# A change to a kernel

A Trainium2 kernel in Tile. Each change is traced through the code before it is run; then its result is given, and at the end why.

## The inputs

From the reference program:

~~~python
kernel_name = 'mk_decoder_postln_d2_seqx_r8_086ed8'
~~~

The reference program's inputs, by name, type and shape:

~~~text
x: float32 [32, 56, 128]
ctx_1024: float32 [32, 1500, 128]
L0_attn_wq: float32 [128, 128]
L0_attn_bq: float32 [128]
L0_attn_wk: float32 [128, 128]
L0_attn_bk: float32 [128]
L0_attn_wv: float32 [128, 128]
L0_attn_bv: float32 [128]
L0_attn_wo: float32 [128, 128]
L0_attn_bo: float32 [128]
L0_xattn_Wk: float32 [128, 128]
L0_xattn_Wv: float32 [128, 128]
L0_xattn_bv: float32 [128]
L0_xattn_Wq: float32 [128, 128]
L0_xattn_bq: float32 [128]
L0_xattn_Wo: float32 [128, 128]
L0_xattn_bo: float32 [128]
L0_ffn_w_up: float32 [8, 512, 128]
L0_ffn_w_down: float32 [8, 128, 512]
L0_ffn_b_up: float32 [8, 512]
L0_ffn_b_down: float32 [8, 128]
L0_ffn_w_router: float32 [8, 128]
L1_attn_ln_g: float32 [128]
L1_attn_ln_b: float32 [128]
L1_attn_mix_w: float32 [128, 1, 3]
L1_attn_mix_b: float32 [128]
L1_attn_Wi: float32 [128, 128]
L1_attn_bi: float32 [128]
L1_attn_Wsin: float32 [128, 32]
L1_attn_bsin: float32 [32]
L1_attn_Wd: float32 [128, 32]
L1_attn_bd: float32 [32]
L1_attn_Wsel: float32 [128, 32]
L1_attn_bsel: float32 [32]
L1_attn_Wso: float32 [32, 128]
L1_attn_bso: float32 [128]
L1_attn_Wg: float32 [128, 128]
L1_attn_bg: float32 [128]
L1_attn_Wout: float32 [128, 128]
L1_attn_bout: float32 [128]
L1_xattn_ln_gamma: float32 [128]
L1_xattn_ln_beta: float32 [128]
L1_xattn_w_q: float32 [128, 1024]
L1_xattn_w_kv: float32 [128, 2048]
L1_xattn_w_out: float32 [1024, 128]
L1_xattn_b_out: float32 [128]
L1_xattn_gate: float32 [1]
L1_ffn_shared_gate: float32 [256, 128]
L1_ffn_shared_up: float32 [256, 128]
L1_ffn_shared_down: float32 [128, 256]
L1_ffn_gate_w: float32 [8, 128, 256]
L1_ffn_up_w: float32 [8, 128, 256]
L1_ffn_down_w: float32 [8, 256, 128]
L1_ffn_router_w: float32 [8, 128]
L1_ffn_routing_bias: float32 [8]
~~~

## The kernel

This version passes the check below. Parts that the changes do not touch are left out, as marked.

~~~python
import math
from contextlib import ExitStack
import concourse.bass as bass
import concourse.tile as tile
from concourse import mybir
from concourse.masks import make_identity
from concourse._compat import with_exitstack
F32 = mybir.dt.float32
AF = mybir.ActivationFunctionType
ALU = mybir.AluOpType
AX = mybir.AxisListType
B, S, D, SK = 32, 56, 128, 1500
TP = 2 * S
NPAIR = B // 2
NJ = 2
G = 2 * NJ
T = NJ * TP
GROUPS = [[0], [1]] + [[p, p + 1] for p in range(2, NPAIR, 2)]
NG = len(GROUPS)
H0, DH0, WIN = 16, 8, 32
H1, DH1 = 16, 64
E = 8
U0, U1 = 512, 256
SD = 32
PK, CK = 125, 12
PSPLIT = 112
NS, CS = 3, 4
EPS = 1e-5
NEG = -1.0e30
SQ = [
    "wq0", "wk0", "wv0", "wo0", "xq0", "xk0", "xv0", "xo0", "wi1", "wg1", "wout1",
]
C_SIN = len(SQ) * D
C_DEC = C_SIN + SD
C_SEL = C_DEC + SD
C_R0 = C_SEL + SD
C_R1 = C_R0 + E
N_SQ = C_R1 + E
VEC = [
# ... lines 40 to 42 left out
C_BUP = len(VEC)
N_VEC = C_BUP + E * U0 // D
SVEC = ["bsin1", "bdec1", "bsel1"]
ROW = ["bo0", "xbo0", "bout1", "xbo1"]
C_RB = len(ROW) * D
C_GATE = C_RB + E
N_ROW = C_GATE + 1
CYCLE = 1 / 2400
MATMUL_MIN, TRANSPOSE = 0.23, 0.145
PRE_US, POST_US, PAIR_US = 67.0, 31.0, 80.5
PROJECT_US = 3.6
BLOCKS = ((0, 512), (512, 384))
# ... lines 55 to 74 left out
):
    nc = tc.nc
    PSUM = bass.MemoryType.PSUM
    P = 128
    NQ = H1 * S
    const = ctx.enter_context(tc.tile_pool(name="const", bufs=1))
    p_s = ctx.enter_context(tc.tile_pool(name="p_s", bufs=3, space=PSUM))
    p_v = ctx.enter_context(tc.tile_pool(name="p_v", bufs=2, space=PSUM))
    p_t = ctx.enter_context(tc.tile_pool(name="p_t", bufs=1, space=PSUM))
    p_f = ctx.enter_context(tc.tile_pool(name="p_f", bufs=2, space=PSUM))
    dram = ctx.enter_context(tc.tile_pool(name="dram", bufs=1, space=bass.MemoryType.DRAM))
    place = {"aside": None}
    def bank(pool, tag):
        if pool is p_f and place["aside"]:
            pool, tag = p_s, "s"
        return pool.tile([P, 512], F32, tag=tag, name=tag)
    class Aside:
        def __init__(self, parts, thread):
            self.parts, self.thread = [[t, 0] for t in parts], thread
            self.slots, self.turn = {}, {}
        def tile(self, shape, tag, bufs):
            n = math.prod(shape[1:])
            if tag not in self.slots:
                self.slots[tag], self.turn[tag] = [], 0
                for _ in range(bufs):
                    part = next(p for p in self.parts if p[1] + n <= p[0].shape[1])
                    assert part is not self.parts[-1] or self.thread.over
                    self.slots[tag].append(part[0][:, part[1] : part[1] + n])
                    part[1] += n
            t = self.slots[tag][self.turn[tag]]
            self.turn[tag] = (self.turn[tag] + 1) % len(self.slots[tag])
            t = t[: shape[0]]
            if len(shape) == 3:
                t = t.rearrange("p (a b) -> p a b", a=shape[1])
            return t
    class Shelf:
        def __init__(self, name, bufs):
            self.pool, self.bufs = ctx.enter_context(tc.tile_pool(name=name, bufs=bufs)), bufs
        def tile(self, shape, dtype, tag, name, bufs=None):
            if place["aside"]:
                return place["aside"].tile(shape, tag, bufs or self.bufs)
            return self.pool.tile(shape, dtype, tag=tag, name=name, bufs=bufs or self.bufs)
    clock = {"pe": 0.0}
    def mm(ps, lhsT, rhs, start=True, stop=True):
        nc.tensor.matmul(ps, lhsT=lhsT, rhs=rhs, start=start, stop=stop)
        n = math.prod(rhs.shape[1:])
        k, m = lhsT.shape[0], math.prod(lhsT.shape[1:])
        part = 0.5 if k <= 32 else 0.25 if m <= 32 else 0.5 if m <= 64 else 1.0
        clock["pe"] += part * max(4 * n * CYCLE + 0.016, MATMUL_MIN)
    def tr(ps, in_):
        k = in_.shape[0]
        nc.tensor.transpose(ps, in_, ident[:k, :k])
        clock["pe"] += TRANSPOSE
    ident = const.tile([P, P], F32, name="ident")
    make_identity(nc, ident)
    sq = const.tile([P, N_SQ], F32, name="sq")
    nc.sync.dma_start(sq[:, : 4 * D], sq_w[:, : 4 * D])
    vec = const.tile([P, N_VEC], F32, name="vec")
    nc.sync.dma_start(vec, vecs)
    row = const.tile([P, N_ROW], F32, name="row")
    nc.sync.dma_start(row, rows.to_broadcast([P, N_ROW]))
    svec = const.tile([SD, len(SVEC)], F32, name="svec")
    nc.sync.dma_start(svec, svecs)
    wso = const.tile([SD, D], F32, name="wso")
    nc.sync.dma_start(wso, wso1)
    bdn = const.tile([E, D], F32, name="bdn")
    nc.sync.dma_start(bdn, bdn0)
    w_sh = const.tile([P, 3 * U1], F32, name="w_sh")
    m1 = const.tile([P, H1, D], F32, name="m1")
    n1 = const.tile([P, H1, D], F32, name="n1")
    cxN = [const.tile([P, CK, D + 1], F32, name=f"cxN{i}") for i in range(2)]
    amN = [const.tile([PK, CK, D + 1], F32, name=f"amN{i}") for i in range(2)]
    amT = const.tile([P, CK // 2, PK, 2], F32, name="amT")
    for t in cxN:
        nc.vector.memset(t[P - 32 :], 0.0)
    for t in (*cxN, *amN):
        nc.gpsimd.memset(t[:, :, D : D + 1], 1.0)
    memT = [dram.tile([32, D // 32, CK * PK], F32, tag=f"memT{b}", name=f"memT{b}") for b in range(B)]
    qo = [const.tile([P, 2, NQ], F32, name=f"qo{i}") for i in range(3)]
    qpad0 = const.tile([P, G, 64], F32, name="qpad")
    nc.gpsimd.memset(qpad0, 0.0)
    hp0 = const.tile([P, G, S + 2], F32, name="hp")
    nc.gpsimd.memset(hp0, 0.0)
    def load_context(t, b):
        rows_of = mem[b].rearrange("(p c) d -> p c d", p=PK)
        for lo, hi in ((0, PSPLIT), (PSPLIT, PK)):
            nc.sync.dma_start(t[lo:hi, :, :D], rows_of[lo:hi])
    def sqw(name):
        i = SQ.index(name)
        return sq[:, i * D : (i + 1) * D]
    def vcol(name):
        i = VEC.index(name)
        return vec[:, i : i + 1]
    def rowb(name):
        i = ROW.index(name)
        return row[:TP, i * D : (i + 1) * D]
    hmask = const.tile([P, H0], F32, name="hmask")
    nc.gpsimd.memset(hmask, 1.0)
    nc.gpsimd.affine_select(
        out=hmask, in_=hmask, compare_op=ALU.is_ge, fill=0.0, base=0,
        pattern=[[-DH0, H0]], channel_multiplier=1,
    )
    nc.gpsimd.affine_select(
        out=hmask, in_=hmask, compare_op=ALU.is_ge, fill=0.0, base=DH0 - 1,
        pattern=[[DH0, H0]], channel_multiplier=-1,
    )
    hmask4 = const.tile([P, 4], F32, name="hmask4")
    nc.vector.tensor_reduce(hmask4, hmask.rearrange("p (g r) -> p r g", g=4), AX.X, ALU.max)
    vmask = const.tile([P, 4, 32], F32, name="vmask")
    nc.gpsimd.memset(vmask, 1.0)
    for base, sign, op in ((0, 1, ALU.is_ge), (DH0 - 1, -1, ALU.is_ge)):
        nc.gpsimd.affine_select(
            out=vmask, in_=vmask, compare_op=op, fill=0.0, base=base,
            pattern=[[-sign * DH0, 4], [sign, 32]], channel_multiplier=0,
        )
    wmask = const.tile([TP, TP], F32, name="wmask")
    nc.gpsimd.memset(wmask, 0.0)
    for base, step, mult in ((WIN, -1, 1), (WIN, 1, -1)):
        nc.gpsimd.affine_select(
            out=wmask, in_=wmask, compare_op=ALU.is_ge, fill=NEG, base=base,
            pattern=[[step, TP]], channel_multiplier=mult,
        )
    nc.gpsimd.affine_select(
        out=wmask[:, :S], in_=wmask[:, :S], compare_op=ALU.is_ge, fill=NEG,
        base=S - 1, pattern=[[0, S]], channel_multiplier=-1,
    )
    nc.gpsimd.affine_select(
        out=wmask[:, S:], in_=wmask[:, S:], compare_op=ALU.is_ge, fill=NEG,
        base=-S, pattern=[[0, S]], channel_multiplier=1,
    )
    eid = const.tile([TP, NJ, E], F32, name="eid")
    nc.gpsimd.iota(
        eid, pattern=[[0, NJ], [1, E]], base=0, channel_multiplier=0,
        allow_small_or_imprecise_dtypes=True,
    )
    eid_far = const.tile([TP, NJ, E], F32, name="eid_far")
    nc.gpsimd.tensor_scalar(eid_far, eid, float(E), None, ALU.add)
    mhalf = const.tile([P, 1], F32, name="mhalf")
    nc.gpsimd.memset(mhalf, -0.5)
    tgate = const.tile([P, 1], F32, name="tgate")
    nc.scalar.activation(tgate, row[:, C_GATE : C_GATE + 1], AF.Tanh)
    gbias = const.tile([TP, D], F32, name="gbias")
    nc.gpsimd.tensor_scalar(gbias, rowb("xbo1"), tgate[:TP], None, ALU.mult)
    hbg = const.tile([P, 1], F32, name="hbg")
    nc.gpsimd.tensor_scalar(hbg, vcol("bg1"), 0.5, None, ALU.mult)
    hsv = const.tile([SD, len(SVEC)], F32, name="hsv")
    nc.gpsimd.tensor_scalar(hsv, svec, 0.5, None, ALU.mult)
    hwso = const.tile([SD, D], F32, name="hwso")
    nc.gpsimd.tensor_scalar(hwso, wso, 0.5, None, ALU.mult)
    def fold_heads(hw):
        for dst, a, b, sc in ((m1, 0, 1, DH1**-0.5), (n1, 2, 3, 1.0)):
            for q in range(2):
                for par in range(2):
                    ps = bank(p_v, "v")
                    r0 = par * DH1
                    for i in range(4):
                        mm(
                            ps[:, i * D : (i + 1) * D],
                            hw[r0 : r0 + DH1, a, 4 * q + i, :],
                            hw[r0 : r0 + DH1, b, 4 * q + i, :],
                        )
                    nc.vector.tensor_scalar_mul(
                        dst[:, 8 * q + par : 8 * q + 8 : 2, :],
                        ps.rearrange("p (h d) -> p h d", h=4), sc,
                    )
                    yield
    sbig = ctx.enter_context(tc.tile_pool(name="sbig", bufs=1))
    mid = Shelf("mid", 1)
    work = Shelf("work", 2)
    tiny = Shelf("tiny", 4)
    wst = ctx.enter_context(tc.tile_pool(name="wst", bufs=2))
    def here(tile, tag):
        return place["aside"].tile(tile.shape, tag, 1) if place["aside"] else tile
    def contexts_0():
        return amN if place["aside"] else cxN
    def wide_tile(tag, n=T, bufs=1):
        return work.tile([P, T], F32, tag=tag, name=tag, bufs=bufs)[:, :n]
    def tok_tile(tag, bufs=2):
        return work.tile([TP, D], F32, tag=tag, name=tag, bufs=bufs)
    def big_tile(i):
        return mid.tile([P, H0 * TP], F32, tag=f"big{i}", name=f"big{i}")
    def hidden_tile():
        return mid.tile([P, U0 // D, T], F32, tag="hT", name="hT", bufs=2)
    def pair(t, j):
        return t[:, j * TP : (j + 1) * TP]
    def linear(lhsT, rhs, n, m=P):
        ps = bank(p_f, "f")
        mm(ps[:m, :n], lhsT, rhs)
        return ps[:m, :n]
    def affine(out, in_, bias, scale=1.0):
        nc.scalar.activation(out, in_, AF.Identity, bias=bias, scale=scale)
    def transposed(tiles):
        ps = bank(p_f, "f")
        for j, t in enumerate(tiles):
            tr(pair(ps, j), t)
        return ps[:, : len(tiles) * TP]
    def to_features(tiles, tag):
        t = wide_tile(tag)[:, : len(tiles) * TP]
        nc.vector.tensor_copy(t, transposed(tiles))
        return t
    def moments(r):
        st = tiny.tile([TP, 6], F32, tag="st", name="st")
        nc.vector.bn_stats(st, r)
        mv = tiny.tile([TP, 2], F32, tag="mv", name="mv")
        nc.vector.bn_aggr(mv, st)
        return mv
    def scaled(r, mv, mul, add, tag, bufs=2):
        rs = tiny.tile([TP, 1], F32, tag="rs", name="rs")
        nc.gpsimd.tensor_scalar(rs, mv[:, 1:2], mul, add, ALU.mult, ALU.add)
        nc.gpsimd.tensor_tensor(rs, rs, mhalf[:TP], ALU.pow)
        y = tok_tile(tag, bufs)
        nc.vector.tensor_scalar(y, r, mv[:, 0:1], rs, ALU.subtract, ALU.mult)
        return y
    def normalize(r, tag, bufs=2):
        return scaled(r, moments(r), 1.0, EPS, tag, bufs)
    def normalize_twice(r, tag, bufs=2):
        mv = moments(r)
        h = scaled(r, mv, 1.0 + EPS, EPS * EPS, "h")
        return scaled(r, mv, 1.0, EPS, tag, bufs), h
    def plus(a, b, tag="r"):
        r = tok_tile(tag)
        nc.vector.tensor_tensor(r, a, b, ALU.add)
        return r
    def ahead(a, b, tag="res", bufs=2):
        r = tok_tile(tag, bufs)
        nc.gpsimd.tensor_tensor(r, a, b, ALU.add)
        return r
    obias = const.tile([TP, D], F32, name="obias")
    nc.vector.tensor_tensor(
        obias, linear(vcol("bv0").to_broadcast([P, TP]), sqw("wo0"), D, TP), rowb("bo0"), ALU.add
    )
    HOP, NORM, LOAD, TURN = 2.5, 6.0, 14.0, 10.0
    def self_attention(xs):
        nj, nt = len(xs), len(xs) * TP
        xT = to_features(xs, "xT")
        res = [ahead(t, obias) for t in xs]
        yield HOP
        qT, kT, oT = wide_tile("qT0", nt), wide_tile("kT0", nt), wide_tile("oT0", nt)
        affine(qT, linear(sqw("wq0"), xT, nt), vcol("bq0"))
        yield 0
        affine(kT, linear(sqw("wk0"), xT, nt), vcol("bk0"))
        yield 0
        vs, kbs = [], []
        for j in range(nj):
            v = hidden_tile().rearrange("p u t -> p (u t)")[:TP, : H0 * 32]
            v = v.rearrange("p (h f) -> p h f", h=H0)
            nc.vector.tensor_tensor(
                v.rearrange("p (i r) f -> p i r f", i=4),
                linear(pair(xT, j), sqw("wv0"), D, TP)
                .rearrange("p (i f) -> p i f", i=4).unsqueeze(2).to_broadcast([TP, 4, 4, 32]),
                vmask[:TP].unsqueeze(1).to_broadcast([TP, 4, 4, 32]),
                ALU.mult,
            )
            kb = mid.tile([P, 4, TP], F32, tag="kb", name="kb", bufs=2)
            nc.gpsimd.tensor_tensor(
                kb,
                pair(kT, j).unsqueeze(1).to_broadcast([P, 4, TP]),
                hmask4.unsqueeze(2).to_broadcast([P, 4, TP]),
                ALU.mult,
            )
            vs.append(v)
            kbs.append(kb)
            yield HOP
        w = 4 * TP
        for j in range(nj):
            s = big_tile(0)[:TP]
            s3 = s.rearrange("p (h k) -> p h k", h=H0)
            mx = tiny.tile([TP, H0], F32, tag="mx16", name="mx16")
            for i0 in (0, 2):
                pss = []
                for i in (i0, i0 + 1):
                    r = slice(32 * i, 32 * i + 32)
# ... lines 347 to 349 left out
                for i, ps in zip((i0, i0 + 1), pss):
# ... lines 351 to 358 left out
                    nc.vector.tensor_reduce(mx[:, c], s3[:, c, :], AX.X, ALU.max)
                    nc.gpsimd.tensor_tensor(
                        s3[:, c, :], s3[:, c, :],
                        mx[:, c].unsqueeze(2).to_broadcast([TP, 4, TP]), ALU.subtract,
                    )
                    nc.scalar.activation(
                        s[:, i * w : (i + 1) * w], s[:, i * w : (i + 1) * w], AF.Exp
                    )
                yield 0
            yield 2.5
            st = big_tile(1)[:TP]
            st3 = st.rearrange("p (h q) -> p h q", h=H0)
            for i in range(4):
                ps = bank(p_f, "f")
                for h in range(4):
                    tr(ps[:TP, h * TP : (h + 1) * TP], s3[:, 4 * i + h, :])
                nc.scalar.copy(st[:, i * w : (i + 1) * w], ps[:TP, :w])
                yield 0
            yield HOP
            pz = bank(p_f, "f")
            for r in range(4):
                for i in range(4):
                    mm(
                        pz[32 * i : 32 * i + 32, :TP], vmask[:TP, r, :], st3[:, 4 * i + r, :],
                        start=(r == 0), stop=(r == 3),
                    )
            po = bank(p_f, "f")
            for r in range(4):
                for i in range(4):
                    mm(
                        po[32 * i : 32 * i + 32, :TP], vs[j][:, 4 * i + r, :],
                        st3[:, 4 * i + r, :], start=(r == 0), stop=(r == 3),
                    )
            rz = work.tile([P, TP], F32, tag="o0", name="o0", bufs=1)
            nc.vector.reciprocal(rz, pz[:, :TP])
            nc.vector.tensor_tensor(pair(oT, j), po[:, :TP], rz, ALU.mult)
            yield HOP
        ys = []
        for j in range(nj):
            ys.append(normalize(plus(linear(pair(oT, j), sqw("wo0"), D, TP), res[j]), "y"))
            yield 0
        yield NORM
        return ys
    def load_x0(pp):
        cxN = contexts_0()
        for i in range(2):
            b = 2 * pp + i
            load_context(cxN[i], b)
    def load_turned(t, b):
        for f in range(D // 32):
            nc.sync.dma_start(t[32 * f : 32 * f + 32], memT[b][:, f])
    def turned(t, b, i):
        big = big_tile(i)
        u = big[:, : CK * P].rearrange("p (f g i r) -> p r g f i", f=D // 32, g=CK // 2, r=2)
        for r in range(2):
            nc.vector.transpose(
                u[:, r], t[:, r::2, :D].rearrange("p g (f j) -> p g f j", j=32)
            )
        u = big[:, : CK * P].rearrange("p (h n) -> p h n", n=64)
        rows_of = memT[b].rearrange("j f (g n) -> j (f g) n", g=CK // 2)
        for k in range(P // 32):
            n = 2 * min(32, PK - 32 * k)
            nc.sync.dma_start(
                rows_of[:, :, 64 * k : 64 * k + n], u[32 * k : 32 * k + 32, :, :n]
            )
        load_turned(big[:, : PK * CK], b)
        return big
    def turned_at_once(t, b, i):
        big = big_tile(i)
        u = big[:, : PK * CK]
        u4 = u.rearrange("p (g k r) -> p g r k", g=CK // 2, r=2)
        for k in range(NS):
            ps = bank(p_f, "f")
            for c in range(CS):
                tr(ps[:, c * PK : (c + 1) * PK], t[:PK, k * CS + c, :D])
            copy = nc.vector.tensor_copy if k == 1 else nc.scalar.copy
            copy(
                u4[:, 2 * k : 2 * k + 2],
                ps[:, : CS * PK].rearrange("p (g r k) -> p g r k", g=2, r=2),
            )
            yield 0
        for f in range(D // 32):
            nc.sync.dma_start(memT[b][:, f], u[32 * f : 32 * f + 32])
        return big
    def cross_attention_0(xs, g):
        nj, nt, nb = len(xs), len(xs) * TP, 2 * len(xs)
        cxN, qpad = contexts_0(), here(qpad0, "qpad")[:, :nb]
        xT = to_features(xs, "xT")
        res = [ahead(t, rowb("xbo0")) for t in xs]
        yield HOP
        qp, oT, vT = wide_tile("qT0", nt), wide_tile("oT0", nt), wide_tile("kT0", nt)
        affine(qp, linear(sqw("xq0"), xT, nt), vcol("xbq0"))
        yield HOP
        nc.scalar.mul(
            qpad[:, :, :S],
            linear(sqw("xk0"), qp, nt).rearrange("p (b s) -> p b s", b=nb),
            1.0 / math.sqrt(D),
        )
        for p in range(nj):
            cxT = []
            for i in range(2):
                b = 2 * GROUPS[g][p] + i
                if g > 1:
                    cxT.append(turned(cxN[i], b, i))
                else:
                    cxT.append((yield from turned_at_once(cxN[i], b, i)))
            yield TURN if g > 1 else 0.4
            pr = cxT[0][:, : PK * CK]
            w = CS * PK
            mx = tiny.tile([P, NS], F32, tag="mx", name="mx")
            for k in range(NS):
                ps = bank(p_f, "f")
                for i in range(2):
                    mm(
                        ps[64 * i : 64 * i + 64, :w], qpad[:, 2 * p + i, :],
                        cxT[i][:, k * w : (k + 1) * w],
                    )
                nc.scalar.copy(pr[:, k * w : (k + 1) * w], ps[:, :w])
                nc.vector.tensor_reduce(
                    mx[:, k : k + 1], pr[:, k * w : (k + 1) * w], AX.X, ALU.max
                )
                yield 0
            nm = tiny.tile([P, 1], F32, tag="nm", name="nm")
            nc.vector.tensor_reduce(nm, mx, AX.X, ALU.max, negate=True)
            for k in range(NS):
                nc.scalar.activation(
                    pr[:, k * w : (k + 1) * w], pr[:, k * w : (k + 1) * w], AF.Exp, bias=nm
                )
            yield 5.0
            pt = cxT[1][:PK, : CK * P].rearrange("p (c q) -> p c q", c=CK)
            for k in range(NS):
                ps = bank(p_f, "f")
                for c in range(CS):
                    lo = (k * CS + c) // 2 * 2 * PK + c % 2
                    tr(ps[:PK, c * P : (c + 1) * P], pr[:, lo : lo + 2 * PK - 1 : 2])
                copy = nc.scalar.copy if k == 1 else nc.vector.tensor_copy
                copy(
                    pt[:, k * CS : (k + 1) * CS, :],
                    ps[:PK].rearrange("p (c q) -> p c q", c=CS),
                )
                yield 0
            yield 0.8
            po = bank(p_f, "f")
            for c in range(CK):
                for i in range(2):
                    mm(
                        po[64 * i : 64 * i + 64, : D + 1], pt[:, c, 64 * i : 64 * i + 64],
                        cxN[i][:PK, c, :], start=(c == 0), stop=(c == CK - 1),
                    )
            rz = tiny.tile([P, 1], F32, tag="rz", name="rz")
            nc.vector.reciprocal(rz, po[:, D : D + 1])
            o = work.tile([P, D], F32, tag="ao0", name="ao0")
# ... lines 511 to 521 left out
            )
            yield LOAD if p + 1 < nj else HOP
        affine(vT, linear(sqw("xv0"), oT, nt), vcol("xbv0"))
        yield HOP
        ys = []
        for j in range(nj):
            ys.append(normalize(plus(linear(pair(vT, j), sqw("xo0"), D, TP), res[j]), "y"))
            yield 0
        yield NORM
        return ys
    def top2(lg):
        nj = lg.shape[1]
        def col(tag):
            return tiny.tile([TP, nj], F32, tag=tag, name=tag, bufs=2)
        def all_(tag):
            return tiny.tile([TP, nj, E], F32, tag=tag, name=tag, bufs=2)
        def wide_of(c):
            return c.unsqueeze(2).to_broadcast([TP, nj, E])
# ... lines 540 to 556 left out
    def mix(picks, weights):
        nj = weights[0].shape[1]
        w = tiny.tile([TP, nj, E], F32, tag="wmix", name="wmix", bufs=2)
        t = tiny.tile([TP, nj, E], F32, tag="wtmp", name="wtmp", bufs=2)
        for dst, (_, hot), p in zip((w, t), picks, weights):
            nc.vector.tensor_tensor(dst, hot, p.unsqueeze(2).to_broadcast([TP, nj, E]), ALU.mult)
        nc.vector.tensor_tensor(w, w, t, ALU.add)
        return w
    def router(xT, c0, nj=NJ):
        ps = bank(p_f, "f")
        for j in range(nj):
            mm(ps[:TP, j * E : (j + 1) * E], pair(xT, j), sq[:, c0 : c0 + E])
        return ps[:TP, : nj * E].rearrange("p (j e) -> p j e", j=nj)
    def down(hT, w, nu, j):
        ps = bank(p_f, "f")
        for u in range(nu):
            mm(
                ps[:TP, :D], pair(hT[:, u, :], j), w[:, u * D : (u + 1) * D],
                start=(u == 0), stop=(u == nu - 1),
            )
        return ps[:TP, :D]
    def experts_0(xs):
        nj, nt = len(xs), len(xs) * TP
        nu = U0 // D
        def weights(e):
            wu = wst.tile([P, U0], F32, tag="w0", name="wu0", bufs=4)
            nc.sync.dma_start(wu, wup0[:, e * U0 : (e + 1) * U0])
            wd = wst.tile([P, U0], F32, tag="w0", name="wd0", bufs=4)
            nc.sync.dma_start(wd, wdn0[:, e * U0 : (e + 1) * U0])
            return wu, wd
        ws = weights(0)
        xT = to_features(xs, "xT")
        yield HOP
        lg = tiny.tile([TP, nj, E], F32, tag="lg", name="lg", bufs=2)
        nc.vector.tensor_copy(lg, router(xT, C_R0, nj))
        picks = top2(lg)
        p1 = tiny.tile([TP, nj], F32, tag="p1", name="p1", bufs=2)
        p2 = tiny.tile([TP, nj], F32, tag="p2", name="p2", bufs=2)
# ... lines 595 to 603 left out
        for e in range(E + 1):
            last = (ws, hT)
            if e < E:
# ... lines 607 to 611 left out
                for u in range(nu):
                    nc.scalar.activation(
                        hT[:, u, :], linear(ws[0][:, u * D : (u + 1) * D], xT, nt), AF.Gelu,
                        bias=vec[:, C_BUP + e * nu + u : C_BUP + e * nu + u + 1],
                    )
                    yield 0
            if e == 0:
                wT = work.tile([E, T], F32, tag="wT", name="wT", bufs=1)[:, :nt]
# ... lines 620 to 624 left out
                for j in range(nj):
                    acc.append(plus(linear(pair(wT, j), bdn, D, TP), xs[j], "acc"))
            else:
                for j in range(nj):
                    nc.vector.scalar_tensor_tensor(
# ... lines 630 to 634 left out
    def recurrent_mixer(both):
        nj, nt, nb = len(both), len(both) * TP, 2 * len(both)
        hp = hp0[:, :nb]
        res, hs = [], [h for _, h in both]
        for t, _ in both:
            r = tok_tile("res")
            nc.vector.scalar_tensor_tensor(r, t, 2.0, rowb("bout1"), ALU.mult, ALU.add)
            res.append(r)
        yield NORM
        affine(
            hp[:, :, 1 : S + 1], transposed(hs).rearrange("p (b s) -> p b s", b=nb),
            vcol("lnb1"), vcol("lng1"),
        )
        mT = wide_tile("xT", nt)
        m3 = mT.rearrange("p (b s) -> p b s", b=nb)
        nc.vector.tensor_scalar(
            m3, hp[:, :, 0:S], vcol("mw0"), vcol("mixb1"), ALU.mult, ALU.add
# ... lines 652 to 658 left out
        def state_in(c0, scale, bias, i):
            t = small[:, i * nt : (i + 1) * nt]
            nc.scalar.activation(
                t, linear(sq[:, c0 : c0 + SD], mT, nt, SD), AF.Tanh, bias=bias[:, i : i + 1],
                scale=scale,
            )
            return t
# ... lines 666 to 671 left out
        u, g = wide_tile("kT0", nt), wide_tile("qT0", nt)
        nc.scalar.activation(u, linear(sqw("wi1"), mT, nt), AF.Tanh, bias=vcol("bi1"))
        new = small[:, 3 * nt : 4 * nt]
        nc.vector.tensor_scalar(new, dec, -0.5, 0.5, ALU.mult, ALU.add)
        nc.vector.tensor_tensor(new, new, xst, ALU.mult)
        nc.vector.tensor_scalar(dec, dec, 0.5, 0.5, ALU.mult, ALU.add)
        nc.vector.memset(dec.rearrange("p (b s) -> p b s", b=nb)[:, :, 0:1], 0.0)
        sta = xst
        nc.vector.tensor_tensor_scan(sta, dec, new, 0.0, ALU.mult, ALU.add)
        nc.vector.scalar_tensor_tensor(sta, sel, 1.0, sta, ALU.add, ALU.mult)
        yield 0
        nc.scalar.activation(g, linear(sqw("wg1"), mT, nt), AF.Tanh, bias=hbg, scale=0.5)
        yield 2.5
        z = wide_tile("oT0", nt)
        nc.vector.scalar_tensor_tensor(
            z, linear(hwso, sta, nt), vcol("bso1"), u, ALU.add, ALU.subtract
        )
        nc.vector.scalar_tensor_tensor(z, g, 1.0, z, ALU.add, ALU.mult)
# ... lines 690 to 692 left out
        for j in range(nj):
            ys.append(
                normalize_twice(plus(linear(pair(z, j), sqw("wout1"), D, TP), res[j]), "y")
            )
            yield 0
# ... lines 698 to 700 left out
    def query_input(both, g):
        nt = len(both) * TP
        for pp, (t, _) in zip(GROUPS[g], both):
            res1[pp] = ahead(t, gbias, "res1", 4)
        hs = [h for _, h in both]
        xT = wide_tile("xT", nt)
        affine(xT, transposed(hs), vcol("xb1"), vcol("xg1"))
        return xT
    def queries_1(xT, g):
        pairs = GROUPS[g]
        nt, nb = len(pairs) * TP, 2 * len(pairs)
        while not projected(pairs[-1] - 3):
            yield None
        for i in range(H1 // 2):
            ps = bank(p_f, "f")
            for k in range(2):
                mm(ps[:, k * nt : (k + 1) * nt], m1[:, 2 * i + k, :], xT)
            src = ps[:, : 2 * nt].rearrange("p (h b s) -> p b h s", h=2, b=nb)
            for j, pp in enumerate(pairs):
                dst = qo[pp % 3][:, :, 2 * i * S : (2 * i + 2) * S]
                copy = nc.scalar.copy if j else nc.vector.tensor_copy
                copy(
                    dst.rearrange("p b (h s) -> p b h s", h=2),
                    src[:, 2 * j : 2 * j + 2],
                )
            yield 0.5
    done = set()
    def projected(pp):
        return pp < 0 or pp in done
    def experts_1(xs):
        nu, nj = U1 // D, len(xs)
        n = nj * TP
        def weights(e):
            t = wst.tile([P, 3 * U1], F32, tag="w1", name="w1", bufs=3)
            for i, w in enumerate((gate1, up1, down1)):
                nc.sync.dma_start(t[:, i * U1 : (i + 1) * U1], w[:, e * U1 : (e + 1) * U1])
            return t
        xT = to_features(xs, "pxT")
        yield HOP
        lg = tiny.tile([TP, nj, E], F32, tag="lg", name="lg", bufs=2)
# ... lines 741 to 748 left out
        p1 = tiny.tile([TP, nj], F32, tag="p1", name="p1", bufs=2)
        p2 = tiny.tile([TP, nj], F32, tag="p2", name="p2", bufs=2)
# ... lines 751 to 759 left out
        for e in range(E + 2):
            last = (ws, hT)
            if e <= E:
# ... lines 763 to 766 left out
                hT = mid.tile([P, nu, T], F32, tag="h1", name="h1", bufs=2)[:, :, :n]
# ... lines 768 to 772 left out
                th = mid.tile([P, nu * T], F32, tag="th", name="th")[:, : nu * n]
# ... lines 774 to 799 left out
    def load_x(g):
        xs = []
        for pp in GROUPS[g]:
            t = tok_tile("xin", 4)
            nc.sync.dma_start(t, x[pp * TP : (pp + 1) * TP, :])
            xs.append(t)
        return xs
    xin = {}
    def behind_experts(acc, g):
        xs = yield from recurrent_mixer([normalize_twice(a, "y") for a in acc])
        xT = query_input(xs, g)
        yield HOP
        yield from queries_1(xT, g)
    def pre(g):
        if g == 1:
            yield from behind_experts(early.pop("acc"), 1)
            return
        xs = xin.pop(g)
        if g + 1 < NG:
            xin[g + 1] = load_x(g + 1)
        xs = yield from self_attention(xs)
        xs = yield from cross_attention_0(xs, g)
        acc = yield from experts_0(xs)
        yield NORM
        yield from behind_experts(acc, g)
    early = {}
    def opening(g):
        xs = load_x(g)
        load_x0(GROUPS[g][0])
        yield 0
        xs = yield from self_attention(xs)
        xs = yield from cross_attention_0(xs, g)
        if g == 0:
            load_attended_T(0)
            acc = yield from experts_0(xs)
            early["weights"] = True
            yield from behind_experts(acc, g)
            return
        load_attended(0)
        while "weights" not in early:
            yield None
        acc = yield from experts_0(xs)
        while not leader.over:
            yield None
        place["aside"] = None
        early["acc"] = []
        for a in acc:
            t = tok_tile("acc")
            nc.gpsimd.tensor_copy(t, a)
            early["acc"].append(t)
    attended = set()
    def post(k):
        xs, t0 = [], k * T
        for pp in (2 * k, 2 * k + 1):
# ... lines 854 to 857 left out
            for h in range(H1):
                mm(
                    ps[:, :TP], n1[:, h, :], qo[pp % 3][:, :, h * S : (h + 1) * S],
                    start=(h == 0), stop=(h == H1 - 1),
                )
            yT = work.tile([P, TP], F32, tag="yT", name="yT")
# ... lines 864 to 876 left out
            for y in (yield from experts_1(xs)):
                nc.sync.dma_start(out[t0 : t0 + TP, :], y)
                t0 += TP
            xs = []
    def attention():
# ... lines 882 to 885 left out
        for i in range(len(blocks) + 2):
            cur = None
            if i < len(blocks):
# ... lines 889 to 892 left out
                s = sbig.tile([P, CK, n], F32, tag=f"s{n}", name=f"s{n}")[:PK]
                m = mid.tile([P, 2, 512], F32, tag="m", name="m")[:PK, :, :n]
                qT = qo[(b // 2) % 3][:, b % 2, q0 : q0 + n]
                cur = (b, q0, n, s)
                for c in range(CK):
                    ps = bank(p_s, "s")
                    mm(ps[:PK, :n], amT[:, c // 2, :, c % 2], qT)
                    nc.scalar.copy(s[:, c, :], ps[:PK, :n])
                    if c % 2 == 1 and c > 1:
                        a = s[:, 0:2, :] if c == 3 else m
                        nc.vector.tensor_tensor(m, a, s[:, c - 1 : c + 1, :], ALU.max)
                    if c % 2 == 0 and tail:
                        tail.pop(0)()
                    if c == 9 and old is not None:
                        outputs(old)
                        old = None
                    if c % 2:
                        yield 0
                nc.vector.tensor_tensor(m[:, 0, :], m[:, 0, :], m[:, 1, :], ALU.max)
                if q0 and b + 1 < B:
                    load_attended_T(b + 1)
            elif old is not None:
                outputs(old)
                old = None
            for f in tail:
                f()
            tail = []
            os = []
            nt = prev[2] // P if prev else 0
            for t in range(max(nt, 2)):
                if t < nt:
                    po = values(prev, t)
                    for k in range(3):
                        next(po)
                        if t == 1 and k == 1 and cur:
                            nb = spread(cur, nm)
                            tail = probabilities(cur, nb)
                            for f in tail[:1]:
                                f()
                            tail = tail[1:]
                        yield 0
                    os.append(next(po))
                elif t == 1 and cur:
                    yield 1.0
                    nb = spread(cur, nm)
                    tail = probabilities(cur, nb)
                if t == 0 and cur:
                    if not nt:
                        yield 1.0
                    nm = maxima(cur, m)
                if t >= 2 and tail:
                    tail.pop(0)()
            if prev:
                old = (prev, os)
            if cur and cur[1] == 0 and cur[0] + 1 < B:
                load_attended(cur[0] + 1)
            prev = cur
    def load_attended(b):
        load_context(amN[b % 2], b)
    def load_attended_T(b):
        load_turned(amT.rearrange("p g k r -> p (g k r)"), b)
    def maxima(blk, m):
        nt = blk[2] // P
        ps = bank(p_t, "t")
        for t in range(nt):
            tr(ps[:, t * PK : (t + 1) * PK], m[:, 0, t * P : (t + 1) * P])
        nm = tiny.tile([P, 4], F32, tag="nm1", name="nm1", bufs=2)
        nc.vector.tensor_reduce(
            nm[:, :nt], ps[:, : nt * PK].rearrange("p (t k) -> p t k", t=nt), AX.X, ALU.max,
            negate=True,
        )
        return nm
    def spread(blk, nm):
        n = blk[2]
        ps = bank(p_t, "t")
        for t in range(n // P):
            tr(ps[:PK, t * P : (t + 1) * P], nm[:, t : t + 1].to_broadcast([P, PK]))
        nb = mid.tile([PK, 512], F32, tag="nb", name="nb")[:, :n]
        nc.scalar.copy(nb, ps[:PK, :n])
        return nb
    def probabilities(blk, nb):
        _, _, n, s = blk
        def part(k):
            c = s[:, 3 * k : 3 * k + 3, :]
            nc.vector.tensor_tensor(
                c, c, nb.unsqueeze(1).to_broadcast([PK, 3, n]), ALU.add
            )
            nc.scalar.activation(c, c, AF.Exp)
        return [lambda k=k: part(k) for k in range(4)]
    def values(blk, t):
        b, _, _, s = blk
        po = bank(p_v, "v")
        for c in range(CK):
            mm(
                po[:, : D + 1], s[:, c, t * P : (t + 1) * P], amN[b % 2][:PK, c, :],
                start=(c == 0), stop=(c == CK - 1),
            )
            if c % 4 == 3:
                yield
        rz = tiny.tile([P, 1], F32, tag="rz1", name="rz1")
        nc.vector.reciprocal(rz, po[:, D : D + 1])
        o = work.tile([P, D], F32, tag="ao", name="ao", bufs=5)
        nc.scalar.activation(o, po[:, :D], AF.Copy, scale=rz)
        yield o
    def outputs(old):
        (b, q0, n, _), os = old
        ps = bank(p_t, "t")
        for t, o in enumerate(os):
            tr(ps[:, t * P : (t + 1) * P], o)
        nc.vector.tensor_copy(qo[(b // 2) % 3][:, b % 2, q0 : q0 + n], ps[:, :n])
        if q0 and b % 2:
            attended.add(b // 2)
    class Thread:
        def __init__(self, gen, aside=None):
            self.gen, self.spent, self.at, self.over = gen, 0.0, 0.0, False
            self.aside = aside
        def step(self):
            t0 = clock["pe"]
            place["aside"] = self.aside
            try:
                lat = next(self.gen)
            except StopIteration:
                lat, self.over = 0, True
            place["aside"] = None
            self.spent += clock["pe"] - t0
            self.at = clock["pe"] + (lat or 0)
            return lat is not None
        def drain(self, *others):
            while not self.over:
                if not self.step():
                    for o in others:
                        if not o.over:
                            o.step()
    flat = sbig.tile([P, CK, 512], F32, tag="s512", name="s512")
    flat = flat.rearrange("p c n -> p (c n)")
    room = sbig.tile([P, CK, 384], F32, tag="s384", name="s384")
    n_hw = 4 * H1 // 2 * D
    hw = flat[:, :n_hw].rearrange("p (a i d) -> p a i d", a=4, i=H1 // 2)
    spare = mid.tile([P, 2, 512], F32, tag="m", name="m")
    folding = Thread(fold_heads(hw))
    aside = Aside([
        spare.rearrange("p c n -> p (c n)"), qo[2].rearrange("p b n -> p (b n)"),
        flat[:, n_hw:], room.rearrange("p c n -> p (c n)"), flat[:, :n_hw],
    ], folding)
    for lo, hi in ((4 * D, 8 * D), (8 * D, N_SQ)):
        nc.sync.dma_start(sq[:, lo:hi], sq_w[:, lo:hi])
    leader, follower = Thread(opening(0)), Thread(opening(1), aside)
    leader.step()
    follower.step()
    nc.sync.dma_start(hw, heads1)
    nc.sync.dma_start(w_sh, shared1)
    place["aside"] = aside
    nc.gpsimd.memset(here(qpad0, "qpad"), 0.0)
    place["aside"] = None
    n = 0
    while not (leader.over and follower.over):
        for t, at in ((leader, 0), (folding, 12), (follower, 6)):
            if n >= at and not t.over:
                t.step()
        n += 1
    load_x0(GROUPS[2][0])
    xin[2] = load_x(2)
    pres = [Thread(pre(g)) for g in range(NG)]
    posts = [Thread(post(k)) for k in range(NPAIR // 2)]
    pres[0].over = True
    main = Thread(attention())
    def until(th, us):
        while not th.over and th.at <= clock["pe"] and th.spent < us:
            if not th.step():
                break
    def finish(th):
        while not th.over:
            if not th.step():
                for i, o in enumerate([o for o in posts if not o.over][:2]):
                    if i == 0 or o.spent < PROJECT_US:
                        o.step()
    while not main.over:
        c0, got = clock["pe"], None
        try:
            got = next(main.gen)
        except StopIteration:
            main.over = True
        main.spent += clock["pe"] - c0
        if got and isinstance(got, tuple):
            for g, pairs in enumerate(GROUPS):
                if pairs[0] <= got[1]:
                    finish(pres[g])
            continue
        at = main.spent / PAIR_US
        g = next((g for g in range(1, NG) if not pres[g].over), None)
        if g == 1:
            until(pres[1], 1e9)
        elif g is not None:
            since = 0 if g == 2 else GROUPS[g - 1][0]
            part = (at - since) / (GROUPS[g][0] - since)
            until(pres[g], PRE_US * part / 0.88)
        k = next((k for k in range(len(posts)) if not posts[k].over), None)
        if k is not None:
            due = 4.0 + max(0.0, POST_US * (at - 2 * k - 2) / 2 / 0.85)
            if k == len(posts) - 1:
# ... lines 1093 to 1102 left out
    def units(w):
        e, u, d = w.shape
        return w.reshape(e, u // D, D, d).transpose(2, 0, 1, 3).reshape(D, -1)
    def heads(w):
        return w.reshape(H1 // 2, 2 * DH1, D).transpose(1, 0, 2)
# ... lines 1108 to 1162 left out
def kernel(**inputs):
# ... lines 1164 to 1167 left out
    for name, a in _packed(inputs).items():
        arrays[f"in_{name}_dram"] = a
        args.append(nc.dram_tensor(f"in_{name}_dram", a.shape, F32, kind="ExternalInput").ap())
    args.append(nc.dram_tensor("out_0_dram", (B * S, D), F32, kind="ExternalOutput").ap())
# ... lines 1172 to 1176 left out
~~~

## The check

Each version is built for the chip and then run in the instruction-level simulator with its race detector on. The run must end, and the outputs must be finite and agree with the reference within bounds. A version can fail by a data race, a semaphore race, a deadlock, NaN or inf, wrong values, a read of memory that it has not written, or a refusal by the build. The simulator fills memory that was never written with NaN and refuses most reads of bytes that still belong to an earlier tile. Tile gives a tile its slot at its first write; tiles of one tag take their slots in the order in which the code first writes them, while other ready work may be reordered; a deadlock over slots is found when the kernel is built.

## Change 1, to the kernel above

~~~diff
--- before.py
+++ after.py
@@ -149,7 +149,7 @@
         nc.vector.memset(t[P - 32 :], 0.0)
     for t in (*cxN, *amN):
         nc.gpsimd.memset(t[:, :, D : D + 1], 1.0)
-    memT = [dram.tile([32, D // 32, CK * PK], F32, tag=f"memT{b}", name=f"memT{b}") for b in range(B)]
+    memT = [dram.tile([P, CK * PK], F32, tag=f"memT{b}", name=f"memT{b}") for b in range(B)]
     qo = [const.tile([P, 2, NQ], F32, name=f"qo{i}") for i in range(3)]
     qpad0 = const.tile([P, G, 64], F32, name="qpad")
     nc.gpsimd.memset(qpad0, 0.0)
@@ -233,9 +233,16 @@
                             hw[r0 : r0 + DH1, a, 4 * q + i, :],
                             hw[r0 : r0 + DH1, b, 4 * q + i, :],
                         )
+                    res = ps.rearrange("p (h d) -> p h d", h=4)
+                    if dst is m1:
+                        res = ps.rearrange("p (h f j) -> p h j f", h=4, j=32)
                     nc.vector.tensor_scalar_mul(
-                        dst[:, 8 * q + par : 8 * q + 8 : 2, :],
-                        ps.rearrange("p (h d) -> p h d", h=4), sc,
+                        dst[:, 8 * q + par : 8 * q + 8 : 2, :]
+                        if dst is n1 else
+                        dst[:, 8 * q + par : 8 * q + 8 : 2, :].rearrange(
+                            "p h (j f) -> p h j f", j=32
+                        ),
+                        res, sc,
                     )
                     yield
     sbig = ctx.enter_context(tc.tile_pool(name="sbig", bufs=1))
@@ -299,6 +306,11 @@
         r = tok_tile(tag, bufs)
         nc.gpsimd.tensor_tensor(r, a, b, ALU.add)
         return r
+    xk0 = const.tile([P, D], F32, name="xk0")
+    nc.gpsimd.tensor_copy(
+        xk0.rearrange("p (j f) -> p f j", j=32),
+        sqw("xk0").rearrange("p (f j) -> p f j", j=32),
+    )
     obias = const.tile([TP, D], F32, name="obias")
     nc.vector.tensor_tensor(
         obias, linear(vcol("bv0").to_broadcast([P, TP]), sqw("wo0"), D, TP), rowb("bo0"), ALU.add
@@ -404,9 +416,6 @@
         for i in range(2):
             b = 2 * pp + i
             load_context(cxN[i], b)
-    def load_turned(t, b):
-        for f in range(D // 32):
-            nc.sync.dma_start(t[32 * f : 32 * f + 32], memT[b][:, f])
     def turned(t, b, i):
         big = big_tile(i)
         u = big[:, : CK * P].rearrange("p (f g i r) -> p r g f i", f=D // 32, g=CK // 2, r=2)
@@ -415,13 +424,13 @@
                 u[:, r], t[:, r::2, :D].rearrange("p g (f j) -> p g f j", j=32)
             )
         u = big[:, : CK * P].rearrange("p (h n) -> p h n", n=64)
-        rows_of = memT[b].rearrange("j f (g n) -> j (f g) n", g=CK // 2)
+        rows_of = memT[b].rearrange("(j f) (g n) -> j (f g) n", f=D // 32, g=CK // 2)
         for k in range(P // 32):
             n = 2 * min(32, PK - 32 * k)
             nc.sync.dma_start(
                 rows_of[:, :, 64 * k : 64 * k + n], u[32 * k : 32 * k + 32, :, :n]
             )
-        load_turned(big[:, : PK * CK], b)
+        nc.sync.dma_start(big[:, : PK * CK], memT[b])
         return big
     def turned_at_once(t, b, i):
         big = big_tile(i)
@@ -437,8 +446,9 @@
                 ps[:, : CS * PK].rearrange("p (g r k) -> p g r k", g=2, r=2),
             )
             yield 0
+        rows_of = memT[b].rearrange("(j f) n -> f j n", f=D // 32)
         for f in range(D // 32):
-            nc.sync.dma_start(memT[b][:, f], u[32 * f : 32 * f + 32])
+            nc.sync.dma_start(rows_of[f], u[32 * f : 32 * f + 32])
         return big
     def cross_attention_0(xs, g):
         nj, nt, nb = len(xs), len(xs) * TP, 2 * len(xs)
@@ -451,7 +461,7 @@
         yield HOP
         nc.scalar.mul(
             qpad[:, :, :S],
-            linear(sqw("xk0"), qp, nt).rearrange("p (b s) -> p b s", b=nb),
+            linear(xk0 if g > 1 else sqw("xk0"), qp, nt).rearrange("p (b s) -> p b s", b=nb),
             1.0 / math.sqrt(D),
         )
         for p in range(nj):
@@ -950,7 +960,7 @@
     def load_attended(b):
         load_context(amN[b % 2], b)
     def load_attended_T(b):
-        load_turned(amT.rearrange("p g k r -> p (g k r)"), b)
+        nc.sync.dma_start(amT.rearrange("p g k r -> p (g k r)"), memT[b])
     def maxima(blk, m):
         nt = blk[2] // P
         ps = bank(p_t, "t")
~~~

### Trace

1. The diff, hunk by hunk.
 - `memT`: each DRAM tile goes from [32, 4, 1500] to [128, 1500], with the same byte count and tags.
 - `fold_heads`: the m1 evacuation writes through "p h (j f) -> p h j f" and reads `ps` through "p (h f j) -> p h j f". It touches bank tag "v" and tile m1.
 - New const tile `xk0` [128, 128], 512 bytes per partition, filled by a GpSimd copy from `sqw("xk0")`, placed just before `obias`.
 - `load_turned` is removed.
 - `turned`: `rows_of` is rewritten, and one DMA loads `big[:, :1500]`.
 - `turned_at_once`: four stores go through `rows_of[f]`.
 - `cross_attention_0`: the lhsT is the new `xk0` for g > 1, otherwise `sqw("xk0")`.
 - `load_attended_T`: one DMA fills amT.

2. Does the new memT order agree between writers and readers? In `turned`, "(j f) (g n) -> j (f g) n" with f=4, g=6 gives n=250. Strides are j 6000, f 1500, g 250, and 6·250 = 1500, so (f g) merges into one dim of 24. The old [32, 4, 1500] tile had the same strides, so the same bytes are written. Row 4j+f holds feature 32f+j. For k=0..3, n is 64, 64, 64 and 2·29 = 58, so the columns end at 192+58 = 250. In `turned_at_once`, `rows_of[f]` is [32, 1500] with row step 4, fed by `u[32f : 32f+32]`, so feature 32f+j again reaches row 4j+f. Both writers agree.

3. What does the single load deliver? Partition 4j+f of `big` or amT receives feature 32f+j. For p=0 that is feature 0, for p=1 feature 32, for p=5 (j=1, f=1) feature 33, and for p=127 (j=31, f=3) feature 127. Every contraction over amT, or over a reloaded `big`, needs its other operand in that order.

4. Does m1 give it? `mm(ps, hw a, hw b)` puts query features on partitions and context features on columns. The source column is h·128+32f+j, with f = 512/(4·32) = 4. The destination is column 4j+f of each head. Shapes are [128, 4, 32, 4] on both sides. In `queries_1`, m1 is lhsT, so its column becomes the output partition, and partition 4j+f of qo holds feature 32f+j. That matches amT in `mm(ps[:PK, :n], amT[:, c // 2, :, c % 2], qT)`. A VectorE read of PSUM with fp32 strides into SBUF is legal. The order is consistent.

5. Does anything else need natural order? n1 keeps the old path: `dst is n1` selects the plain view and `res` is "p (h d)". `values` uses amN with natural columns, `outputs` transposes them to natural partitions in qo, and n1's rows are natural. Nothing mismatches there.

6. Do groups 0 and 1 still pair correctly? For g ≤ 1, `turned_at_once` returns `big` as transposed by TensorE, in natural order, and the lhsT is `sqw("xk0")`, also natural. For g > 1, `turned` returns the permuted reload and the lhsT is `xk0`. The copy maps source column 32f+j to destination column 4j+f, which is the required order. The index arithmetic is right.

7. Who writes the bytes that the new copy reads, and when? `SQ.index("xk0")`: wq0 0, wk0 1, wv0 2, wo0 3, xq0 4, xk0 5. So `sqw("xk0")` is `sq[:, 640:768]`. The first load is `nc.sync.dma_start(sq[:, : 4 * D], sq_w[:, : 4 * D])`, which covers columns 0 to 511. Columns 640 to 767 come from the loop `for lo, hi in ((4 * D, 8 * D), (8 * D, N_SQ))`, whose first trip is 512 to 1023.

8. Which comes first in program order? The `nc.gpsimd.tensor_copy` into `xk0` is not inside a generator or a function. It stands in the kernel's body between `def ahead` and `obias`, and is traced when the body reaches it. The loop with (4·D, 8·D) stands far below, after `flat`, `room`, `spare`, `folding` and `aside`, and just before the two Threads are made. The copy is therefore traced before the DMA that fills its source. Dependencies come from the traced order, so this pair is write-after-read: the DMA is ordered behind the copy. No wait can make the copy see the weights.

9. Could another line fill those columns earlier? Between the `sq` tile and the copy, the printed writers of sq are only the 4·D load. The tiles loaded next are vec, row, svec, wso and bdn, all separate. The omitted lines up to there are 40-42 and 55-74; the latter run up to the signature's closing `):`, ahead of `const.tile([P, N_SQ], ...)`. The neighbouring `obias` reads `sqw("wo0")`, columns 384 to 511, inside the first load, which is why it is safe where it stands. The old code first read `sqw("xk0")` in `cross_attention_0`, whose threads step after the loop.

10. Could those bytes hold something defined? sq comes from const with bufs=1, among the first tiles, with no earlier tile released before it. Columns 640 to 767 of all 128 partitions have never been written, so all 16384 elements read are the fill, NaN.

11. What would follow if the read were let through? `xk0` is never written again, so for g=2 `linear(xk0, qp, nt)` would be NaN, and so would qpad, the scores and the outputs from pair 2 on. That is the downstream form of the same fault. It comes after the read itself.

12. Remaining places. The WAR between the GpSimd copy and the DMA is ordered by traced dependencies, so it is no race. The amT load follows the memT stores through the tracked DRAM tile. Inside `turned`, the four stores read `big` and the reload overwrites it; all are tracked accesses. The space growth is 512 bytes per partition and the total cannot be formed here. The GpSimd copy is SBUF to SBUF with fp32 step 4 (16 bytes), which costs speed only.

13. Weighing: the permutation is consistent at every use, and only the position of the `xk0` copy is wrong. It reads `sq[:, 640:768]` before any write, certain on every schedule, and among the early instructions of the run. The forecast is a failure by reading never-written memory, with NaN as its later symptom.

Verdict before the run: it reads memory that it has not written, or goes out of bounds (chance of passing: 3 in 100).

### Result

The version read memory that it had not written, or went out of bounds.

~~~text
RuntimeError: Attempt to read data for sbuf tensor sq_77 (id: 7) accessed memory that's uninitialized
~~~

## Trying a fix

Steps 7 and 8 found this fault. The message's `sq_77` is the tile `sq`, and the read it refuses is the GpSimd copy into `xk0` from `sq[:, 640:768]`. A repair can trace that copy after the loop's first load, columns 512 to 1023; `obias`, on columns 384 to 511, can stay.

~~~diff
--- before.py
+++ after.py
@@ -308,8 +308,4 @@
         return r
     xk0 = const.tile([P, D], F32, name="xk0")
-    nc.gpsimd.tensor_copy(
-        xk0.rearrange("p (j f) -> p f j", j=32),
-        sqw("xk0").rearrange("p (f j) -> p f j", j=32),
-    )
     obias = const.tile([TP, D], F32, name="obias")
     nc.vector.tensor_tensor(
@@ -1047,4 +1043,8 @@
     for lo, hi in ((4 * D, 8 * D), (8 * D, N_SQ)):
         nc.sync.dma_start(sq[:, lo:hi], sq_w[:, lo:hi])
+    nc.gpsimd.tensor_copy(
+        xk0.rearrange("p (j f) -> p f j", j=32),
+        sqw("xk0").rearrange("p (f j) -> p f j", j=32),
+    )
     leader, follower = Thread(opening(0)), Thread(opening(1), aside)
     leader.step()
~~~

The copy now reads after the load it depends on, so Tile makes it wait for columns 640 to 767. Its only reader, `linear` for g > 1, is traced after the opening threads. The tile and its 512 bytes per partition are unchanged, and the failing version already got through the build. What remains is a second fault hidden behind the early stop, in the permuted stores, reloads or `m1`; the feature orders agree on recount, so a pass is likely. Chance of passing: 92 in 100.

The patched version passed the check.

The pass confirms that the early read was the only fault the check finds, and that the permuted stores, reloads and `m1` fit `xk0`. The patched version was not run on a chip. The patch cures the fault: the same copy is now traced after the load that fills its columns, and it keeps the whole change. The two hunks were run only together, and no other place needs mending.

## Why change 1 failed

Tile takes dependencies from the order in which the code is traced. In straight code, with no run-time loop and no `tile_critical` body, as here, a write traced after a read of the same bytes is ordered behind that read and cannot supply its data. The rule comes from the code's order and Tile's tracking of accesses. Before the change, the first read of these columns was in `cross_attention_0`, whose threads step after the loop.

The fault is real on a chip too: `xk0` would be built from whatever SBUF held and never rewritten, so `linear(xk0 if g > 1 else sqw("xk0"), qp, nt)` would give wrong scores from group 2 on (not run).

The trace in hindsight. The forecast before the first run was right, and steps 7 and 8 decided it. The patched version's pass bears out, in the simulator, steps 2 to 6: the order 4j+f agrees among `memT`, amT, m1 and `xk0`. Step 11's NaN in the outputs was not reached, since the run stopped at the read. Step 9 relied on lines 55-74 ending at the signature, which the printed `):` supports.

To carry over. When a change adds or moves a read of part of a tile that is loaded in pieces, compute the columns it reads and check that every load that fills any of them is traced before it. A neighbouring read of the same tile may lie in an earlier piece.
